# A change to a kernel

A Trainium2 kernel in raw Bass for eight cores. Each change is traced through the code before it is run; then its result is given, and at the end why.

## The inputs

From the reference program:

~~~python
kernel_name = 'mk_macaron_d1_jaxref_1024_568159'
def setup_inputs(seed: int = 0):
    np.random.seed(seed)
    _w = jnp.asarray
    def _L0_attn_setup():
        import jax, jax.numpy as jnp
        import numpy as np
        HEADS = 16
        DIM_HEAD = 64
        SCALE = DIM_HEAD ** (-0.5)
        EPS = 1e-05
        def layer_norm(x, gamma):
            mu = jnp.mean(x, axis=-1, keepdims=True)
            var = jnp.var(x, axis=-1, keepdims=True)
            return (x - mu) * jax.lax.rsqrt(var + EPS) * gamma
        key = jax.random.key(seed)
        ks = jax.random.split(key, 5)
        B, S, D = (2, 2048, 1024)
        x = jax.random.normal(ks[0], (B, S, D), dtype=jnp.float32)
        gamma = jnp.ones((D,), dtype=jnp.float32)
        Wq = jax.random.normal(ks[1], (D, HEADS * DIM_HEAD), dtype=jnp.float32) * D ** (-0.5)
        Wkv = jax.random.normal(ks[2], (D, 2 * DIM_HEAD), dtype=jnp.float32) * D ** (-0.5)
        Wo = jax.random.normal(ks[3], (HEADS * DIM_HEAD, D), dtype=jnp.float32) * (HEADS * DIM_HEAD) ** (-0.5)
        return {'x': x, 'gamma': gamma, 'Wq': Wq, 'Wkv': Wkv, 'Wo': Wo}
    _L0_attn_in = _L0_attn_setup()
    def _L0_ffn_setup():
        import jax, jax.numpy as jnp
        import numpy as np
        import math
        BETA = 0.9
        THRESHOLD = 1.0
        NUM_STEPS = 5
        ALPHA = 2.0
        @jax.custom_vjp
        def spike_fn(u):
            return (u > 0).astype(u.dtype)
        def _spike_fwd(u):
            return (spike_fn(u), u)
        def _spike_bwd(u, g):
            s = jnp.pi / 2.0 * ALPHA * u
            return (g * (ALPHA / 2.0) / (1.0 + s * s),)
        spike_fn.defvjp(_spike_fwd, _spike_bwd)
        key = jax.random.key(seed)
        k1, k2, k3 = jax.random.split(key, 3)
        n_embd = 1024
        x = jax.random.normal(k1, (4, 2048, n_embd), dtype=jnp.float32)
        W_fc = jax.random.normal(k2, (4 * n_embd, n_embd), dtype=jnp.float32) / math.sqrt(n_embd)
        W_proj = jax.random.normal(k3, (n_embd, 4 * n_embd), dtype=jnp.float32) / math.sqrt(4 * n_embd)
        return {'x': x, 'W_fc': W_fc, 'W_proj': W_proj}
    _L0_ffn_in = _L0_ffn_setup()
    _d = {
        "L0_attn_x": _L0_attn_in["x"],
        "L0_attn_gamma": _L0_attn_in["gamma"],
        "L0_attn_Wq": _L0_attn_in["Wq"],
        "L0_attn_Wkv": _L0_attn_in["Wkv"],
        "L0_attn_Wo": _L0_attn_in["Wo"],
        "L0_ffn_W_fc": _L0_ffn_in["W_fc"],
        "L0_ffn_W_proj": _L0_ffn_in["W_proj"],
    }
    _x0 = _d["L0_attn_x"]
    _d["L0_attn_x"] = jax.random.normal(jax.random.fold_in(jax.random.key(seed), 1), (8, 2048, 1024), dtype=_x0.dtype)
    del _x0
    return _d
~~~

## The kernel

This version passes the check below. Parts that the changes do not touch are left out, as marked.

~~~python
import contextlib
import math
import numpy as np
import concourse.bass as bass
import concourse.mybir as mybir
from concourse.bass_utils import run_bass_kernel_spmd
F32 = mybir.dt.float32
BF16 = mybir.dt.bfloat16
AF = mybir.ActivationFunctionType
ALU = mybir.AluOpType
AXX = mybir.AxisListType.X
THETA = (0.24419431388378143, 0.4639692008495331, 0.6861860156059265,
         0.9059608578681946, 1.083978533744812)
D = 1024
DC = 8
S = 2048
TB = 512
FF = 4096
FCN = 32
DH = 64
# ... lines 21 to 31 stand in the diff
UNITS = [(tb, pc, j) for tb in range(4) for pc in range(NP) for j in range(chunks_of(tb))]
UNIT = {key: u for u, key in enumerate(UNITS)}
UNITS_UPTO = [sum(NP * chunks_of(t) for t in range(tb)) for tb in range(5)]
DIAG = [u for u, (tb, pc, j) in enumerate(UNITS) if j >= 4 * tb]
DIAG_NO = {u: n for n, u in enumerate(DIAG)}
def first_col(u):
    tb, _, j = UNITS[u]
    return max(0, j - 4 * tb) * 128
def attention_slots(units):
    slots = []
    waiting = []
    scale = []
# ... lines 44 to 58 stand in the diff
            u = waiting[0][0]
            if at - waiting[0][1] < (AV_LAG + 1 if u in DIAG_NO else AV_LAG):
                break
            if UNITS[u][2] == 0 and at < free_from:
                break
            waiting.pop(0)
            slot.append(("AV", u))
# ... lines 66 to 72 left out
class Side:
    def __init__(self):
        self.steps = []
    def add(self, at, *steps):
        for step in steps:
            self.steps.append((at, len(self.steps), step))
    def weave(self, dense, base):
        todo = [(at + base, step) for at, _, step in sorted(self.steps)]
# ... lines 81 to 89 left out
STORED_FIRST = (4, 5, 6, 7)
# ... lines 91 to 96 left out
def up_pass(f, blocks, lead):
    chunks = fc_chunks(f, blocks[0])
    fcs = [(tb, 4 * g + k) for tb in blocks for g in chunks[:lead // 4] for k in range(4)]
# ... lines 100 to 105 stand in the diff
    dense = []
# ... lines 107 to 119 stand in the diff
            dense.append(steps)
    last = [("SPK", f, *tiles[-1], part) for part in range(3)] + [("SXS", name, *tiles[-1])]
    return dense, last
# ... lines 123 to 197 stand in the diff
        split = 1 + max(n for n, slot in enumerate(slots) if ("NMV", b, NP - 1) in slot)
        for slot in slots:
            if wo_at and at >= wo_at + 18 and not normed and begins_pair(slot):
                normed = True
                for dc in range(DC):
                    side.add(at + 0.75 * dc, ("CS", 2, b, dc))
                at += 8.0
# ... lines 205 to 207 left out
                for dc in range(DC):
                    side.add(apply_from + 1 + dc, ("AP", 2, b, dc), ("LX", 2, b + 1, dc))
                at += 4.0
            side.add(at, *slot)
            for step in slot:
                if step == ("NMV", b, NP - 1):
                    wo_at = 2 * math.ceil(at / 2) + 6.0
# ... lines 215 to 244 stand in the diff
        return ("o", step[2] // 4, step[1])
    return None
def with_weights(order):
    first, last = {}, {}
    for n, (_, step) in enumerate(order):
        c = chunk_of(step)
        if c is not None:
# ... lines 252 to 261 left out
    for at, (key, step) in enumerate(order):
        if at in ahead:
            out.append((key, ("WB", ahead[at])))
        out.append((key, step))
        out += [(key, ("WL", n)) for n in behind.get(at, ())]
    return out, seq
def writer_of(c):
    kind, i, use = c
    if kind in ("q", "o"):
        return kind, i, 0
    return kind, i, (0, 0 if kind == "fc" and i in STORED_FIRST else 1)
def from_f32(c):
    return c == writer_of(c) or c[0] in ("fc", "wp") and c[2] < writer_of(c)[2]
def written_back(c):
    return c == writer_of(c)
PLACED, CHUNKS = with_weights(tile_order())
ORDER = [step for _, step in PLACED]
SHIFT = {
    "ACT": {"CS": -3, "GQ": -2, "GN": 4},
    "DVE": {"CS": -3},
    "POOL": {"CS": -3, "WL": 2},
# ... lines 283 to 289 left out
def numbered(kind, key=lambda s: s[1:], only=lambda s: True):
# ... lines 291 to 299 left out
UP_NO = numbered("UP", lambda s: s[1:4], lambda s: s[4] == 1)
RELU_A = numbered("UP", lambda s: s[1:4], lambda s: s[4] == 1 and not relu_on_vector(*s[1:4]))
RELU_V = numbered("UP", lambda s: s[1:4], lambda s: s[4] == 1 and relu_on_vector(*s[1:4]))
DN_NO = numbered("DN", lambda s: s[1:4], lambda s: s[4] == 7)
CS_NO = numbered("CS")
FIN_NO = numbered("FIN")
AP_V = numbered("AP", only=lambda s: not subtract_on_pool(s))
AP_P = numbered("AP", only=lambda s: subtract_on_pool(s))
Q_NO = numbered("Q", lambda s: s[1:3], lambda s: s[3] == 1)
WO_NO = numbered("WO")
NM_NO = numbered("NMA")
SX_NO = {k: n - 1 for k, n in numbered("SXL").items()}
LN_SEQ = list(FIN_NO)
WB_NO = {}
for _s in ORDER:
# ... lines 315 to 320 left out
    kind = step[0]
# ... lines 322 to 327 left out
    if kind in ("KV", "VT"):
# ... lines 329 to 332 left out
def bank_table():
    bank, before = {}, {}
    held = [[None, -2], [None, -1]]
    for n, step in enumerate(ORDER):
        tile, begins, ends = tile_of(step)
        if begins:
# ... lines 339 to 341 left out
            before[tile] = held[b][0]
            held[b] = [tile, len(ORDER)]
        if ends:
# ... lines 345 to 350 stand in the diff
    nc = bass.Bass("TRN2", target_bir_lowering=False, dynamic_dma_scratch_size=4096)
    xin = nc.dram_tensor("xin", [D, S], F32, kind="ExternalInput").ap()
# ... lines 353 to 360 left out
    x1d = nc.dram_tensor("x1d", [D, S], F32, kind="Internal").ap()
# ... lines 362 to 369 left out
    AO = nc.alloc_sbuf_tensor("AO", [128, 2 * DC * 512], BF16)
    QS = nc.alloc_sbuf_tensor("QS", [128, 2 * NP * 512], BF16)
    PT = nc.alloc_sbuf_tensor("PT", [128, NPT * 1024], BF16)
# ... lines 373 to 375 left out
    VT = nc.alloc_sbuf_tensor("VT", [128, 512], BF16)
    LNX = nc.alloc_sbuf_tensor("LNX", [128, DC * 512], F32)
    SX = nc.alloc_sbuf_tensor("SX", [128, NSX * 512], F32)
    MU = nc.alloc_sbuf_tensor("MU", [128, 512], F32)
# ... lines 380 to 383 left out
    XB = nc.alloc_sbuf_tensor("XB", [128, 2 * 512], BF16)
    XQ = nc.alloc_sbuf_tensor("XQ", [128, 2 * 512], BF16)
    ACC = nc.alloc_sbuf_tensor("ACC", [128, 2 * 512], BF16)
# ... lines 387 to 390 left out
    SEL = nc.alloc_sbuf_tensor("SEL", [128, 240], BF16)
# ... lines 392 to 398 left out
    SPP = [nc.alloc_psum_tensor(f"sp{i}", [128, 1024], F32) for i in range(2)]
# ... lines 400 to 411 left out
    def xn_t(tb, dc):
        return XN[:, ((tb % 2) * DC + dc) * 512:((tb % 2) * DC + dc + 1) * 512]
    def ao_t(tb, dc, p0=0, pn=128):
        return AO[p0:p0 + pn, ((tb % 2) * DC + dc) * 512:((tb % 2) * DC + dc + 1) * 512]
    def q_t(tb, pc, o=0, p0=0, pn=128):
        return QS[p0:p0 + pn, ((tb % 2) * NP + pc) * 512 + o:((tb % 2) * NP + pc + 1) * 512]
    def p_t(u, hl, o):
        return PT[:, (u % NPT) * 1024 + hl * 512 + o:(u % NPT) * 1024 + hl * 512 + 512]
    def p_both(u, o, n):
        return PT[:, (u % NPT) * 1024:(u % NPT + 1) * 1024].rearrange(
            "p (h n) -> p h n", h=2)[:, :, o:o + n]
    def s_both(u, o):
        return SPP[u % 2][:, :].rearrange("p (h n) -> p h n", h=2)[:, :, o:512]
    def r2_t(tb):
# ... lines 426 to 431 stand in the diff
        return t[:, (n % 2) * 512:(n % 2 + 1) * 512]
    def x_tile(dram, tb, dc):
        return dram[dc * 128:(dc + 1) * 128, tb * 512:(tb + 1) * 512]
# ... lines 435 to 438 left out
    with contextlib.ExitStack() as stack:
        def sem(name):
            return stack.enter_context(nc.semaphore(name))
# ... lines 442 to 448 stand in the diff
        k_dup = [sem(f"k_dup{i}") for i in range(2)]
        v_const = sem("v_const")
        v_cs = sem("v_cs")
        p_cs = sem("p_cs")
        a_cs = sem("a_cs")
# ... lines 454 to 457 left out
        x2_out = [sem(f"x2_out{i}") for i in range(DC)]
# ... lines 459 to 461 left out
        v_ap = sem("v_ap")
        p_ap = sem("p_ap")
        t_up = sem("t_up")
# ... lines 465 to 467 left out
        t_dn = sem("t_dn")
        v_sp = sem("v_sp")
# ... lines 470 to 474 left out
        t_q = sem("t_q")
        v_q = sem("v_q")
        a_gs = sem("a_gs")
# ... lines 478 to 488 left out
        t_av = sem("t_av")
# ... lines 490 to 492 left out
        v_wo = sem("v_wo")
        def free_of(key):
            kind, at = key[0], key[1:]
# ... lines 496 to 499 left out
            if kind == "KV":
                return v_kv, 2 * (at[0] + 1)
            if kind == "VT":
                return v_vt, at[0] + 1
            if kind == "Q":
                return v_q, Q_NO[at]
            return v_wo, WO_NO[at]
# ... lines 507 to 517 stand in the diff
                     if from_f32(CHUNKS[k]) == from_f32(CHUNKS[n])]
            return (w_cast if from_f32(CHUNKS[n]) else w_in)[n % NW], 16 * len(alike)
        def chunk_back(n):
            return w_back[n % NW], 16 * WB_NO[n]
        def x_applied(ln, tb, dc):
# ... lines 523 to 530 stand in the diff
            n = FIN_NO[(ln, tb)] - 1
            return LN_SEQ[n - 1] if n else None
        def tensor_program(E):
            E.wait_ge(v_const, 1)
            for step in ORDER:
                kind = step[0]
                if kind == "CS":
                    _, ln, tb, dc = step
# ... lines 539 to 546 left out
                    if (ln, tb) in CAST_BY_VECTOR:
                        E.wait_ge(v_cs, CS_V[step[1:]])
                    else:
                        E.wait_ge(p_cs, CS_P[step[1:]])
                    E.matmul(OA[:], ONED[:], two(XB, n), start=(dc == 0), stop=(dc == DC - 1))
                    E.wait_ge(a_cs, n)
                    E.matmul(OB[:], ONED[:], two(XQ, n), start=(dc == 0),
                             stop=(dc == DC - 1)).then_inc(t_cs, 1)
                elif kind == "UP":
                    _, f, tb, fc, half = step
# ... lines 557 to 593 left out
                elif kind == "Q":
                    _, tb, oc, half = step
# ... lines 596 to 603 left out
                    for dc in range(4 * half, 4 * half + 4):
                        mm = E.matmul(bank[:], w_tile(n, dc * 512 + (oc % 4) * 128), ao_t(tb, dc),
                                      start=(dc == 0), stop=(dc == DC - 1))
                        if dc == DC - 1:
                            mm.then_inc(t_q, 1)
                elif kind == "VT":
# ... lines 610 to 612 left out
                    E.wait_ge(*free_of(G_BEFORE[("VT", tb)]))
# ... lines 614 to 620 left out
                elif kind == "GQ":
                    _, tb, pc = step
                    if pc == 0:
                        if tb:
                            E.wait_ge(v_gq, tb)
                        if steps_before(step, "AS"):
                            E.wait_ge(a_ex, steps_before(step, "AS"))
                    E.wait_ge(a_gs, tb * NP + pc + 1)
                    E.matmul(SPP[0][:, 0:512], SEL[:, 112 - 16 * pc:240 - 16 * pc], two(ACC, pc),
                             start=(pc == 0), stop=(pc == NP - 1)).then_inc(t_gq, 1)
                elif kind == "GK":
                    tb = step[1]
                    if tb:
                        E.wait_ge(v_gk, tb)
                    if steps_before(step, "AS"):
                        E.wait_ge(a_ex, steps_before(step, "AS"))
                    E.wait_ge(a_gk, tb + 1)
                    E.matmul(SPP[0][:, 512:1024], ONE[0:64, :], VT[0:64, :],
                             start=True, stop=True).then_inc(t_gk, 1)
                elif kind == "GF":
# ... lines 641 to 644 left out
                    if steps_before(step, "AS"):
                        E.wait_ge(a_ex, steps_before(step, "AS"))
                    E.matmul(SPP[1][:, 0:8], ONE[:], R8[:], start=True, stop=True).then_inc(t_gb, 1)
                elif kind == "AS":
                    u = step[1]
                    tb, pc, j = UNITS[u]
# ... lines 651 to 653 left out
                    if j == 0:
                        E.wait_ge(v_gp, steps_before(step, "GF"))
# ... lines 656 to 661 left out
                elif kind == "AV":
                    u = step[1]
                    tb, pc, j = UNITS[u]
# ... lines 665 to 674 left out
                    last = j == chunks_of(tb) - 1
# ... lines 676 to 691 left out
        def vector_program(E):
# ... lines 693 to 700 left out
            E.memset(SEL[:, 112:128], 1.0).then_inc(v_const, 1)
            for step in order_on("DVE"):
                kind = step[0]
                if kind == "CS" and step[1:3] in CAST_BY_VECTOR:
                    _, ln, tb, dc = step
                    n = CS_NO[step[1:]]
# ... lines 707 to 713 stand in the diff
                    E.wait_ge(a_mu, n)
                    if n > 1:
                        E.wait_ge(a_r, n - 1)
                        done = sum(1 for k in LN_SEQ[:n - 1] if k[0] == 1)
                        if done:
                            E.wait_ge(a_t2, done)
# ... lines 720 to 723 left out
                elif kind == "AP" and step[1] == 1 and not subtract_on_pool(step):
                    _, ln, tb, dc = step
                    if dc == 0:
# ... lines 727 to 733 stand in the diff
                    if dc == 0:
                        E.wait_ge(a_mu, FIN_NO[(ln, tb)])
# ... lines 736 to 742 stand in the diff
                    if relu_on_vector(f, tb, fc):
                        E.wait_ge(t_up, UP_NO[(f, tb, fc)])
                        E.tensor_scalar_max(h, g_bank(("UP", f, tb, fc))[:], 0.0).then_inc(v_rl, 1)
                        E.drain()
                    else:
                        E.wait_ge(a_rl, RELU_A[(f, tb, fc)])
                    E.tensor_mul(h, h, h).then_inc(v_h, 1)
                elif kind == "YC":
                    _, f, tb, dc = step
                    E.wait_ge(t_dn, DN_NO[(f, tb, dc)])
                    E.wait_ge(a_r, FIN_NO[(2 * f, tb)])
                    E.tensor_mul(Y[:], g_bank(("DN", f, tb, dc))[:], r2_t(tb)).then_inc(v_y, 1)
                    E.drain()
                elif kind == "SPK":
                    _, f, tb, dc, part = step
                    n = DN_NO[(f, tb, dc)]
                    y = Y[:]
                    acc = two(ACC, n)
                    if part == 0:
                        E.tensor_single_scalar(acc, y, THETA[0], ALU.is_ge)
                        E.drain()
                        E.scalar_tensor_tensor(acc, y, THETA[1], acc, ALU.is_ge, ALU.add)
                        E.drain()
                    elif part == 1:
                        E.scalar_tensor_tensor(acc, y, THETA[2], acc, ALU.is_ge, ALU.add)
                        E.drain()
# ... lines 769 to 779 stand in the diff
                    n = CHUNK_NO[("q", half, sb)]
                    E.wait_ge(*chunk_in(n))
                    E.wait_ge(c_in, 48)
                    for dc in range(DC):
# ... lines 784 to 787 left out
                elif kind == "KV":
# ... lines 789 to 791 left out
                    E.wait_ge(a_r, FIN_NO[(1, tb)])
                    E.tensor_mul(KT[0:64, tb * 512:(tb + 1) * 512], bank[0:64, :],
                                 RR[0:64, :]).then_inc(v_kv, 1)
                    E.tensor_mul(VT[64:128, :], bank[64:128, :], RR[64:128, :]).then_inc(v_kv, 1)
                elif kind == "VT":
                    tb = step[1]
                    E.wait_ge(t_vt, tb + 1)
                    E.tensor_copy(
                        VA[:, tb * 512:(tb + 1) * 512].rearrange("p (c n) -> p c n", n=128)[:, :, 64:128],
                        g_bank(("VT", tb))[:, 0:256].rearrange("p (c n) -> p c n", n=64)).then_inc(v_vt, 1)
                elif kind == "Q" and step[3] == 1:
                    _, tb, oc, _ = step
# ... lines 804 to 808 left out
                    E.tensor_mul(q_t(tb, oc), g_bank(("Q", tb, oc))[:], T2[:]).then_inc(v_q, 1)
                elif kind == "GK":
                    tb = step[1]
                    E.wait_ge(t_gk, tb + 1)
                    E.reduce_max(KM[:, tb:tb + 1], SPP[0][:, 512:1024], axis=AXX).then_inc(v_gk, 1)
# ... lines 814 to 827 left out
                elif kind == "NMV":
                    _, tb, pc = step
                    n = NM_NO[(tb, pc)]
                    E.wait_ge(a_nm, 3 * n)
                    E.wait_ge(t_q, Q_NO[(tb, NP - 1)])
                    E.tensor_mul(ao_t(tb, pc, 0, 64), OA[0:64, :], T2[0:64, :]).then_inc(v_nm, 1)
                    E.tensor_mul(ao_t(tb, pc, 64, 64), OB[64:128, :], T2[64:128, :]).then_inc(v_nm, 1)
# ... lines 835 to 841 stand in the diff
            E.wait_ge(v_const, 1)
            lns = 0
            for step in order_on("ACT"):
                kind = step[0]
                if kind == "CS":
                    _, ln, tb, dc = step
                    n = CS_NO[step[1:]]
# ... lines 849 to 855 stand in the diff
                    before = ln_before(ln, tb)
                    E.wait_ge(t_cs, 8 * n)
                    if before is not None:
                        E.wait_ge(*x_applied(*before, DC - 2))
                        E.wait_ge(*x_applied(*before, DC - 1))
                    E.activation(MU[:], OA[:], AF.Copy).then_inc(a_mu, 1)
                elif kind == "RST":
                    _, ln, tb = step
                    n = FIN_NO[(ln, tb)]
                    before = ln_before(ln, tb)
# ... lines 866 to 868 left out
                    if ln == 2:
                        E.wait_ge(v_y, DN_NO[(0, tb, DC - 1)])
# ... lines 871 to 874 left out
                    E.activation(r, r, AF.Exp, scale=-0.5 if ln == 1 else -1.0).then_inc(a_r, 1)
                    if ln == 1:
                        if tb:
                            E.wait_ge(v_q, Q_NO[(tb - 1, NP - 1)])
# ... lines 879 to 886 left out
                elif kind == "UP" and step[4] == 1:
                    _, f, tb, fc, _ = step
                    if relu_on_vector(f, tb, fc):
                        continue
                    E.wait_ge(t_up, UP_NO[(f, tb, fc)])
                    E.activation(h_t(tb, fc), g_bank(("UP", f, tb, fc))[:], AF.Relu).then_inc(a_rl, 1)
                elif kind == "GK":
# ... lines 894 to 897 left out
                    E.activation(VT[0:64, :], KT[0:64, tb * 512:(tb + 1) * 512],
                                 AF.Square).then_inc(a_gk, 1)
                elif kind == "GQ":
                    _, tb, pc = step
                    n = tb * NP + pc
                    E.wait_ge(v_q, Q_NO[(tb, pc)])
                    if n >= 2:
                        E.wait_ge(t_gq, n - 1)
                    E.activation(two(ACC, pc), q_t(tb, pc), AF.Square).then_inc(a_gs, 1)
                elif kind == "GN":
                    tb = step[1]
                    ncb = NCB[:, tb * 8:(tb + 1) * 8]
                    E.wait_ge(v_gp, tb + 1)
                    E.activation(ncb, PR[:], AF.Ln).then_inc(a_gp, 1)
# ... lines 912 to 915 left out
                elif kind == "AS":
                    u = step[1]
                    tb, pc, j = UNITS[u]
                    o = first_col(u)
# ... lines 920 to 925 stand in the diff
                                 bias=NCB[:, tb * 8 + pc:tb * 8 + pc + 1]).then_inc(a_ex, 1)
                elif kind == "NMA":
                    _, tb, pc = step
                    n = NM_NO[(tb, pc)]
                    E.wait_ge(t_av, UNIT[(tb, pc, chunks_of(tb) - 1)] + 1)
                    E.wait_ge(v_q, Q_NO[(2 * (tb // 2) + 1, NP - 1)])
# ... lines 932 to 937 left out
        def sync_program(E):
            for step in order_on("SP"):
# ... lines 940 to 954 stand in the diff
                    if i >= NSX:
                        E.wait_ge(sx_out[i % NSX], 16 * (i // NSX))
                    if stage == "F2":
                        E.wait_ge(x2_out[dc], 16 * (tb + 1))
                    E.dma_start(out=sx_t(i), in_=x_tile(xin if stage == "F1" else x2d, tb,
                                                        dc)).then_inc(sx_in[i % NSX], 16)
                elif kind == "XS":
                    _, tb, dc = step
                    E.wait_ge(v_wo, WO_NO[(tb, dc)])
# ... lines 964 to 969 stand in the diff
                        dst = x1d
                    else:
                        E.wait_ge(v_sp, DN_NO[(1, tb, dc)])
                        dst = xout
                    E.dma_start(out=x_tile(dst, tb, dc), in_=sx_t(i)).then_inc(sx_out[i % NSX], 16)
                elif kind == "KV":
# ... lines 976 to 979 left out
                elif kind == "WB":
# ... lines 981 to 984 left out
                    else:
                        E.wait_ge(*chunk_in(n))
                    E.dma_start(out=dram_pieces({"fc": fc16, "wp": wp16, "q": wq16, "o": wo16}[c], i),
                                in_=w_slot(n)).then_inc(w_back[n % NW], 16)
                elif kind == "WL" and not from_f32(CHUNKS[step[1]]):
                    n = step[1]
                    c, i, use = CHUNKS[n]
# ... lines 992 to 999 left out
            for i in range(NSX):
                E.wait_ge(sx_out[i], 16 * len([k for k in SX_NO.values() if k % NSX == i]))
        def gpsimd_program(E):
            E.dma_start(out=GAM[:], in_=gamd).then_inc(c_in, 16)
            for step in order_on("POOL"):
                kind = step[0]
                if kind == "WL" and from_f32(CHUNKS[step[1]]):
# ... lines 1007 to 1015 stand in the diff
                        E.wait_ge(*chunk_back(n - NW))
                    E.dma_start(out=w_slot(n),
                                in_=dram_pieces({"fc": wfc, "wp": wpj, "q": wq, "o": wo}[c], i)).then_inc(w_cast[n % NW], 16)
# ... lines 1019 to 1021 left out
                elif kind == "CS" and step[1:3] not in CAST_BY_VECTOR:
                    _, ln, tb, dc = step
                    n = CS_NO[step[1:]]
# ... lines 1025 to 1038 stand in the diff
                    E.wait_ge(a_ex, u + 1)
                    E.wait_ge(c_in, 48)
                    E.tensor_tensor(p_both(u, o, 128), p_both(u, o, 128),
# ... lines 1042 to 1055 left out
def make_inputs(x, gamma, Wq, Wkv, Wo, W_fc, W_proj):
# ... lines 1057 to 1065 left out
    at = np.arange(128)
# ... lines 1067 to 1083 left out
~~~

## The check

Each version is built for the chip and then run in the instruction-level simulator with its race detector on. The run must end, and the outputs must be finite and agree with the reference within bounds. A version can fail by a data race, a semaphore race, a deadlock, NaN or inf, wrong values, a read of memory that it has not written, or a refusal by the build. The simulator fills memory that was never written with NaN and refuses most reads of bytes that still belong to an earlier tile.

## Change 1, to the kernel above

~~~diff
--- before.py
+++ after.py
@@ -21,11 +21,14 @@
 NP = 8
 EPS = 1e-5
 NW = 4
-NPT = 6
+NPT = 8
 NSX = 3
 PIECE = 1024
 PIECES = 4096 // PIECE
 AV_LAG = 2
+FIRST_LEAD = 8
+FIRST_AT = 3
+TOGETHER = 2
 NM_LAG = 2
 def chunks_of(tb):
     return 4 * tb + 4
@@ -44,15 +47,19 @@
     free_from = 0
     todo = list(units)
     at = 0
+    next_scores = 0
     while todo or waiting or scale:
         at += 1
         slot = [("NMV", *pair) for pair, since in scale if at - since >= NM_LAG]
         if slot:
             free_from = at + 1
             scale = []
-        if todo and len(waiting) < NPT:
-            waiting.append((todo.pop(0), at))
-            slot.append(("AS", waiting[-1][0]))
+        if todo and len(waiting) + TOGETHER <= NPT and at >= next_scores:
+            for u in todo[:TOGETHER]:
+                waiting.append((u, at))
+                slot.append(("AS", u))
+            todo = todo[TOGETHER:]
+            next_scores = at + TOGETHER
         for _ in range(2):
             if not waiting or scale:
                 break
@@ -100,6 +107,8 @@
     for g in chunks[lead // 4:]:
         fcs += [(tb, fc) for tb in blocks for fc in range(4 * g, 4 * g + 4)]
     return [[("UP", f, tb, fc, half)] for tb, fc in fcs for half in (0, 1)]
+def on_chip(f, tb):
+    return f == 0 and tb < 2
 def down_pass(f, blocks):
     name = "F1" if f == 0 else "F2"
     tiles = [(tb, dc) for dc in range(DC) for tb in blocks]
@@ -107,13 +116,13 @@
     for i, (tb, dc) in enumerate(tiles):
         for e in range(8):
             steps = [("DN", f, tb, dc, e)]
-            if i == 0 and e == 0:
+            if i == 0 and e == 0 and not on_chip(f, tb):
                 steps = [("SXL", name, *tiles[0]), ("SXL", name, *tiles[1])] + steps
             if i > 0 and e in (1, 3, 5):
                 steps.append(("SPK", f, *tiles[i - 1], e // 2))
                 if e == 5:
                     steps.append(("SXS", name, *tiles[i - 1]))
-            if e == 6 and i + 2 < len(tiles):
+            if e == 6 and i + 2 < len(tiles) and not on_chip(f, tb):
                 steps.append(("SXL", name, *tiles[i + 2]))
             if e == 7:
                 steps.append(("YC", f, tb, dc))
@@ -123,75 +132,90 @@
 def tile_order():
     head = [("LX", 0, 0, dc) for dc in range(DC)]
     head += [("CS", 0, 0, dc) for dc in range(DC)] + [("FIN", 0, 0), ("RST", 0, 0)]
+    head += [("LX", 0, 1, dc) for dc in range(DC)]
     head += [("AP", 0, 0, dc) for dc in range(DC)]
-    head += [("LX", 0, 1, dc) for dc in range(DC)]
     side = Side()
     for dc in range(DC):
-        side.add(2 * (dc // 2) + 2, ("CS", 0, 1, dc))
-        side.add(dc // 2 + 12, ("AP", 0, 1, dc))
-        side.add(17, ("LX", 0, 2, dc))
-    side.add(9, ("FIN", 0, 1))
-    side.add(12, ("RST", 0, 1))
+        side.add(FIRST_AT + 2 * (dc // 2), ("CS", 0, 1, dc))
+        side.add(FIRST_AT + 10 + dc // 2, ("AP", 0, 1, dc))
+        side.add(60 + dc, ("LX", 0, 2, dc))
+    side.add(FIRST_AT + 7, ("FIN", 0, 1))
+    side.add(FIRST_AT + 10, ("RST", 0, 1))
     for dc in range(DC):
         side.add(136 + 2 * (dc // 2), ("CS", 0, 2, dc))
         side.add(147 + 4 * dc, ("AP", 0, 2, dc), ("LX", 0, 3, dc))
-        side.add(180 + 2 * (dc // 2), ("CS", 0, 3, dc))
-        side.add(191 + 4 * dc, ("AP", 0, 3, dc))
+        side.add(188 + 2 * (dc // 2), ("CS", 0, 3, dc))
+        side.add(199 + 4 * dc, ("AP", 0, 3, dc))
     side.add(143, ("FIN", 0, 2))
     side.add(146, ("RST", 0, 2))
-    side.add(187, ("FIN", 0, 3))
-    side.add(190, ("RST", 0, 3))
+    side.add(195, ("FIN", 0, 3))
+    side.add(198, ("RST", 0, 3))
     down, last = down_pass(0, (0, 1))
-    dense = up_pass(0, (0, 1), 8) + down
-    for dc in range(6):
-        side.add(192 + 8 * dc, ("LX", 1, 0, dc))
-        side.add(240 + 2 * dc, ("CS", 1, 0, dc))
+    dense = up_pass(0, (0, 1), FIRST_LEAD) + down
+    for dc in range(7):
+        side.add(max(204, 128 + 16 * dc + 17), ("CS", 1, 0, dc))
     order = [(-100, step) for step in head] + side.weave(dense, 0)
     dense = []
-    for f, blocks, lead in ((0, (2, 3), 0), (1, (0, 1), 4), (1, (2,), 0), (1, (3,), 0)):
-        first = up_pass(f, blocks, lead)
-        first[0] += last
-        dense += first
-        down, last = down_pass(f, blocks)
-        dense += down
+    for f, blocks, lead, parts in ((0, (2, 3), 0, ((2,), (3,))), (1, (0, 1), 4, ((0, 1),)),
+                                   (1, (2,), 0, ((2,),)), (1, (3,), 0, ((3,),))):
+        for n, first in enumerate(up_pass(f, blocks, lead)):
+            dense.append(first + (last if n == 0 else []))
+        for k, part in enumerate(parts):
+            down, tail = down_pass(f, part)
+            if k:
+                down[0] += last
+            last = tail
+            dense += down
     side = Side()
-    for sb, until, then in ((0, 130, 200), (1, 195, 330)):
+    for sb, until, then in ((0, 125, 198), (1, 190, 330)):
         base = 256 * sb
         b = 2 * sb
-        if sb:
-            for dc in range(6):
-                side.add(base - 22 + dc, ("LX", 1, b, dc))
-                side.add(base - 14 + 2 * dc, ("CS", 1, b, dc))
-        side.add(base + 6, ("LX", 1, b, 6), ("LX", 1, b, 7))
-        side.add(base + 13, ("CS", 1, b, 6), ("CS", 1, b, 7), ("FIN", 1, b))
-        side.add(base + 16, ("RST", 1, b))
+        if sb == 0:
+            kv = base + 13
+            side.add(base + 3, ("CS", 1, b, 7), ("FIN", 1, b))
+            side.add(base + 5, ("RST", 1, b))
+            for dc in range(DC):
+                side.add(base + 4, ("AP", 1, b, dc))
+        else:
+            kv = wo_at + 30
+            for dc in range(DC):
+                side.add(wo_at - 1, ("LX", 1, b, dc))
+                side.add(wo_at + 8 + dc, ("CS", 1, b, dc))
+                side.add(wo_at + 18, ("AP", 1, b, dc))
+            side.add(wo_at + 16, ("FIN", 1, b))
+            side.add(wo_at + 19, ("RST", 1, b))
+            for dc in range(DC):
+                side.add(max(base - 20 + dc, base - 64 + 8 * dc + 17), ("LX", 1, b + 1, dc))
+        if sb == 0:
+            side.add(base + 6, ("GW", 0, 0), ("GW", 0, 1))
+        side.add(kv, ("KV", b))
+        for oc in range(8):
+            side.add(kv + 2 + 2 * (oc - oc // 3), ("Q", b, oc, 0), ("Q", b, oc, 1))
+            if oc >= 2:
+                side.add(kv + 2 + 2 * (oc - oc // 3), ("GQ", b, oc - 2))
+        side.add(kv + 4, ("GK", b), ("VT", b))
+        side.add(kv + 16, ("GQ", b, 6), ("GQ", b, 7), ("GR", b))
+        side.add(kv + 19, ("GF", b), ("GN", b))
+        fin = kv + 16 if sb == 0 else base + 14
+        for oc in range(8):
+            side.add(fin - 11 + 1.25 * oc if sb == 0 or oc < 6 else fin - 2, ("CS", 1, b + 1, oc))
+        side.add(fin, ("FIN", 1, b + 1))
+        side.add(fin + 3, ("RST", 1, b + 1))
         for dc in range(DC):
-            side.add(base + 15, ("AP", 1, b, dc))
-            side.add(base + 14 + dc, ("LX", 1, b + 1, dc))
-        if sb == 0:
-            side.add(base + 18, ("GW", 0, 0), ("GW", 0, 1))
-        side.add(base + 26, ("KV", b))
+            side.add(fin + 2, ("AP", 1, b + 1, dc))
+            if sb:
+                side.add(fin + 1 + dc, ("LX", 2, b, dc))
+        kv = fin + 12
+        side.add(kv, ("KV", b + 1))
         for oc in range(8):
-            side.add(base + 28 + 2 * (oc - oc // 3), ("Q", b, oc, 0), ("Q", b, oc, 1))
+            side.add(kv + 2 + 2 * (oc - oc // 3), ("Q", b + 1, oc, 0), ("Q", b + 1, oc, 1))
             if oc >= 2:
-                side.add(base + 28 + 2 * (oc - oc // 3), ("GQ", b, oc - 2))
-            side.add(base + 31 + 1.25 * oc, ("CS", 1, b + 1, oc))
-        side.add(base + 30, ("GK", b), ("VT", b))
-        side.add(base + 42, ("GQ", b, 6), ("GQ", b, 7), ("GR", b), ("FIN", 1, b + 1))
-        side.add(base + 45, ("GF", b), ("GN", b))
-        side.add(base + 45, ("RST", 1, b + 1))
-        for dc in range(DC):
-            side.add(base + 44, ("AP", 1, b + 1, dc))
-            side.add(base + 43 + dc, ("LX", 2, b, dc))
-        side.add(base + 54, ("KV", b + 1))
-        for oc in range(8):
-            side.add(base + 56 + 2 * (oc - oc // 3), ("Q", b + 1, oc, 0), ("Q", b + 1, oc, 1))
-            if oc >= 2:
-                side.add(base + 56 + 2 * (oc - oc // 3), ("GQ", b + 1, oc - 2))
-        side.add(base + 58, ("GK", b + 1), ("VT", b + 1))
-        side.add(base + 68, ("GQ", b + 1, 6), ("GQ", b + 1, 7), ("GR", b + 1))
-        side.add(base + 71, ("GF", b + 1), ("GN", b + 1))
-        at = base + 72.0
+                side.add(kv + 2 + 2 * (oc - oc // 3), ("GQ", b + 1, oc - 2))
+        side.add(kv + 4, ("GK", b + 1), ("VT", b + 1))
+        side.add(kv + 14, ("GQ", b + 1, 6), ("GQ", b + 1, 7), ("GR", b + 1))
+        side.add(kv + 17, ("GF", b + 1), ("GN", b + 1))
+        begin = kv + 18.0 - base
+        at = base + begin
         wo_at = None
         normed = False
         slots = attention_slots(range(UNITS_UPTO[b], UNITS_UPTO[b + 2]))
@@ -215,30 +239,33 @@
                     for dc in range(DC):
                         side.add(wo_at + 2 * dc, ("WO", b, dc), ("XS", b, dc))
             if wo_at is None:
-                at += (until - 72.0) / split
+                at += (until - begin) / split
             else:
                 at += (then - until - 12.0) / (len(slots) - split)
         wo_at = 2 * math.ceil(at / 2) + 2.0
         for dc in range(DC):
             side.add(wo_at + 2 * dc, ("WO", b + 1, dc), ("XS", b + 1, dc))
-            side.add(wo_at + 2 * dc + 5, ("CS", 2, b + 1, dc))
-        side.add(wo_at + 21, ("FIN", 2, b + 1))
-        side.add(wo_at + 24, ("RST", 2, b + 1))
+            side.add(wo_at + (19 + dc if sb == 0 else 2 * dc + 5), ("CS", 2, b + 1, dc))
+        done = wo_at + (28 if sb == 0 else 21)
+        side.add(done, ("FIN", 2, b + 1))
+        side.add(done + 3, ("RST", 2, b + 1))
         for dc in range(DC):
-            side.add(wo_at + 25 + dc / 2, ("AP", 2, b + 1, dc))
+            side.add(done + 4 + dc / 2, ("AP", 2, b + 1, dc))
     return order + side.weave(dense, 256) + [(2000, step) for step in last]
-def group_of(f, tb):
-    return tb // 2 if f == 0 or tb < 2 else tb - 1
-def blocks_of(f, group):
-    return [tb for tb in range(4) if group_of(f, tb) == group]
+def group_of(kind, f, tb):
+    if kind == "fc" and f == 0:
+        return tb // 2
+    return max(0, tb - 1)
+def blocks_of(kind, f, group):
+    return [tb for tb in range(4) if group_of(kind, f, tb) == group]
 def chunk_of(step):
     kind = step[0]
     if kind == "UP":
-        return ("fc", step[3] // 4, (step[1], group_of(step[1], step[2])))
+        return ("fc", step[3] // 4, (step[1], group_of("fc", step[1], step[2])))
     if kind == "DN":
-        return ("wp", step[3], (step[1], group_of(step[1], step[2])))
+        return ("wp", step[3], (step[1], group_of("wp", step[1], step[2])))
     if kind == "Q":
-        return ("q", step[2] // 4, step[1] // 2)
+        return ("q", step[2] // 4, max(0, step[1] - 1))
     if kind == "GW":
         return ("q", step[2], step[1])
     if kind == "WO":
@@ -345,6 +372,17 @@
             held[bank[tile]][1] = n
     return bank, before
 G_BANK, G_BEFORE = bank_table()
+def home_of(ln, tb):
+    if ln == 0:
+        return ("LNX", "AO", "QS", "QS")[tb]
+    return "PT" if ln == 1 and tb in (1, 2) else "LNX"
+def made_on_chip(ln, tb):
+    return ln == 2 and tb == 0 or ln == 1 and tb < 2
+LX_NO = {}
+for _s in ORDER:
+    if _s[0] == "LX":
+        LX_NO[_s[1:]] = 1 + sum(1 for k in LX_NO if k[2] == _s[3] and home_of(*k[:2]) == home_of(*_s[1:3]))
+HOME_BEFORE = {(0, 3): (0, 2), (2, 1): (2, 0), (1, 3): (2, 1), (2, 2): (1, 3), (2, 3): (2, 2)}
 def steps_before(at_step, kind):
     return sum(1 for s in ORDER[:ORDER.index(at_step)] if s[0] == kind)
 def build_program():
@@ -426,6 +464,12 @@
         return R2[:, tb * 512:(tb + 1) * 512]
     def lnx_t(dc):
         return LNX[:, dc * 512:(dc + 1) * 512]
+    def x_t(ln, tb, dc):
+        home = home_of(ln, tb)
+        if home == "LNX":
+            return lnx_t(dc)
+        room = {"AO": AO, "QS": QS, "PT": PT}[home]
+        return room[:, dc * 1024:(dc + 1) * 1024].bitcast(F32)
     def sx_t(i):
         return SX[:, (i % NSX) * 512:(i % NSX + 1) * 512]
     def two(t, n):
@@ -442,7 +486,8 @@
         w_cast = [sem(f"w_cast{i}") for i in range(NW)]
         w_in = [sem(f"w_in{i}") for i in range(NW)]
         w_back = [sem(f"w_back{i}") for i in range(NW)]
-        lx_in = [sem(f"lx_in{i}") for i in range(DC)]
+        x_in = {home: [sem(f"x_in_{home}{i}") for i in range(DC)] for home in ("LNX", "AO", "QS", "PT")}
+        x1_out = [sem(f"x1_out{i}") for i in range(DC)]
         sx_in = [sem(f"sx_in{i}") for i in range(NSX)]
         sx_out = [sem(f"sx_out{i}") for i in range(NSX)]
         c_in = sem("c_in")
@@ -507,11 +552,11 @@
         def last_read_of(n):
             kind, i, use = CHUNKS[n]
             if kind == "fc":
-                return t_up, max(UP_NO[(use[0], tb, 4 * i + k)] for tb in blocks_of(*use) for k in range(4))
+                return t_up, max(UP_NO[(use[0], tb, 4 * i + k)] for tb in blocks_of(kind, *use) for k in range(4))
             if kind == "wp":
-                return t_dn, max(DN_NO[(use[0], tb, i)] for tb in blocks_of(*use))
+                return t_dn, max(DN_NO[(use[0], tb, i)] for tb in blocks_of(kind, *use))
             if kind == "q":
-                return t_q, max(Q_NO[(2 * use + t, 4 * i + k)] for t in (0, 1) for k in range(4))
+                return t_q, max(Q_NO[(tb, 4 * i + k)] for tb in blocks_of("q", 0, use) for k in range(4))
             return t_wo, max(WO_NO[(use, 4 * i + k)] for k in range(4))
         def chunk_in(n):
             alike = [k for k in range(n % NW, n + 1, NW)
@@ -523,8 +568,16 @@
             at = (ln, tb, dc)
             return (p_ap, AP_P[at]) if at in AP_P else (v_ap, AP_V[at])
         def x_ready(ln, tb, dc):
-            return (v_wo, WO_NO[(tb, dc)]) if ln == 2 else (lx_in[dc], 16 * FIN_NO[(ln, tb)])
+            if ln == 2:
+                return v_wo, WO_NO[(tb, dc)]
+            if made_on_chip(ln, tb):
+                return v_sp, DN_NO[(0, tb, dc)]
+            return x_loaded(ln, tb, dc)
+        def x_loaded(ln, tb, dc):
+            return x_in[home_of(ln, tb)][dc], 16 * LX_NO[(ln, tb, dc)]
         def stored(stage, tb, dc):
+            if stage == "F1" and tb == 1:
+                return x1_out[dc], 16
             i = SX_NO[(stage, tb, dc)]
             return sx_out[i % NSX], 16 * (i // NSX + 1)
         def ln_before(ln, tb):
@@ -707,7 +760,7 @@
                     E.wait_ge(*x_ready(ln, tb, dc))
                     if n > 2:
                         E.wait_ge(t_cs, n - 2)
-                    E.tensor_copy(two(XB, n), lnx_t(dc)).then_inc(v_cs, 1)
+                    E.tensor_copy(two(XB, n), x_t(ln, tb, dc)).then_inc(v_cs, 1)
                 elif kind == "FIN":
                     _, ln, tb = step
                     n = FIN_NO[(ln, tb)]
@@ -727,7 +780,7 @@
                         E.wait_ge(a_mu, FIN_NO[(ln, tb)])
                         if tb >= 2:
                             E.wait_ge(t_wo, WO_NO[(tb - 2, DC - 1)])
-                    E.tensor_sub(ao_t(tb, dc), lnx_t(dc), MU[:]).then_inc(v_ap, 1)
+                    E.tensor_sub(ao_t(tb, dc), x_t(ln, tb, dc), MU[:]).then_inc(v_ap, 1)
                 elif kind == "AP" and step[1] != 1:
                     _, ln, tb, dc = step
                     k = 2 * ln + tb if ln == 2 else tb
@@ -736,7 +789,7 @@
                         if k >= 2:
                             use = (k - 2) // 4, (k - 2) % 4
                             E.wait_ge(t_up, UP_NO[use + (last_fc(*use),)])
-                    E.tensor_sub(xn_t(tb, dc), lnx_t(dc), MU[:]).then_inc(v_ap, 1)
+                    E.tensor_sub(xn_t(tb, dc), x_t(ln, tb, dc), MU[:]).then_inc(v_ap, 1)
                 elif kind == "UP" and step[4] == 1:
                     _, f, tb, fc, _ = step
                     h = h_t(tb, fc)
@@ -769,11 +822,15 @@
                         E.scalar_tensor_tensor(acc, y, THETA[3], acc, ALU.is_ge, ALU.add)
                         E.drain()
                     else:
-                        i = SX_NO[("F1" if f == 0 else "F2", tb, dc)]
                         E.scalar_tensor_tensor(acc, y, THETA[4], acc, ALU.is_ge, ALU.add)
                         E.drain()
-                        E.wait_ge(sx_in[i % NSX], 16 * (i // NSX + 1))
-                        E.scalar_tensor_tensor(sx_t(i), acc, 0.1, sx_t(i),
+                        if on_chip(f, tb):
+                            old, new = x_t(0, tb, dc), x_t(1, tb, dc)
+                        else:
+                            i = SX_NO[("F1" if f == 0 else "F2", tb, dc)]
+                            E.wait_ge(sx_in[i % NSX], 16 * (i // NSX + 1))
+                            old = new = sx_t(i)
+                        E.scalar_tensor_tensor(new, acc, 0.1, old,
                                                ALU.mult, ALU.add).then_inc(v_sp, 1)
                 elif kind == "GW":
                     _, sb, half = step
@@ -835,7 +892,10 @@
                 elif kind == "WO":
                     _, tb, dc = step
                     E.wait_ge(t_wo, WO_NO[(tb, dc)])
-                    E.wait_ge(lx_in[dc], 16 * FIN_NO[(2, tb)])
+                    if made_on_chip(2, tb):
+                        E.wait_ge(*x_applied(1, tb, dc))
+                    else:
+                        E.wait_ge(*x_loaded(2, tb, dc))
                     E.tensor_add(lnx_t(dc), g_bank(("WO", tb, dc))[:], lnx_t(dc)).then_inc(v_wo, 1)
         def scalar_program(E):
             E.preload_act_table_set("natural_log_exp_and_others")
@@ -849,7 +909,7 @@
                     E.wait_ge(*x_ready(ln, tb, dc))
                     if n > 2:
                         E.wait_ge(t_cs, n - 2)
-                    E.activation(two(XQ, n), lnx_t(dc), AF.Square).then_inc(a_cs, 1)
+                    E.activation(two(XQ, n), x_t(ln, tb, dc), AF.Square).then_inc(a_cs, 1)
                 elif kind == "FIN":
                     _, ln, tb = step
                     n = FIN_NO[(ln, tb)]
@@ -920,6 +980,12 @@
                     if j == 0:
                         E.wait_ge(a_gp, 3 * (tb + 1))
                     E.wait_ge(t_s, u + 1)
+                    if u == 0:
+                        for dc in range(DC):
+                            E.wait_ge(x1_out[dc], 16)
+                    if u in (0, UNITS_UPTO[2]):
+                        E.wait_ge(*x_applied(1, 1 if u == 0 else 2, DC - 2))
+                        E.wait_ge(*x_applied(1, 1 if u == 0 else 2, DC - 1))
                     if u >= NPT:
                         E.wait_ge(t_av, u - NPT + 1)
                     E.activation(p_both(u, o, 512 - o), s_both(u, o), AF.Exp,
@@ -940,15 +1006,19 @@
                 kind = step[0]
                 if kind == "LX":
                     _, ln, tb, dc = step
-                    before = ln_before(ln, tb)
-                    if before is not None:
+                    if (ln, tb) == (0, 1) and dc == 0:
+                        E.wait_ge(*chunk_in(0))
+                    if (ln, tb) == (1, 2) and dc == 0:
+                        E.wait_ge(t_av, UNITS_UPTO[2])
+                    if (ln, tb) in HOME_BEFORE:
+                        before = HOME_BEFORE[(ln, tb)]
                         E.wait_ge(*x_applied(*before, dc))
                         if before[0] == 2:
                             E.wait_ge(x2_out[dc], 16 * (before[1] + 1))
                     if ln:
                         E.wait_ge(*stored("F1", tb, dc))
-                    E.dma_start(out=lnx_t(dc),
-                                in_=x_tile(x1d if ln else xin, tb, dc)).then_inc(lx_in[dc], 16)
+                    E.dma_start(out=x_t(ln, tb, dc),
+                                in_=x_tile(x1d if ln else xin, tb, dc)).then_inc(x_in[home_of(ln, tb)][dc], 16)
                 elif kind == "SXL":
                     _, stage, tb, dc = step
                     i = SX_NO[step[1:]]
@@ -964,6 +1034,12 @@
                     E.dma_start(out=x_tile(x2d, tb, dc), in_=lnx_t(dc)).then_inc(x2_out[dc], 16)
                 elif kind == "SXS":
                     _, stage, tb, dc = step
+                    if stage == "F1" and on_chip(0, tb):
+                        if tb == 1:
+                            E.wait_ge(v_sp, DN_NO[(0, tb, dc)])
+                            E.dma_start(out=x_tile(x1d, tb, dc),
+                                        in_=x_t(1, tb, dc)).then_inc(x1_out[dc], 16)
+                        continue
                     i = SX_NO[step[1:]]
                     if stage == "F1":
                         E.wait_ge(v_sp, DN_NO[(0, tb, dc)])
@@ -1007,9 +1083,9 @@
                     n = step[1]
                     c, i, _ = CHUNKS[n]
                     if n < 2:
-                        E.wait_ge(lx_in[4 * n + 3], 16)
+                        E.wait_ge(x_in["LNX"][4 * n + 3], 16)
                     elif n < NW:
-                        E.wait_ge(*chunk_in(n - 2))
+                        E.wait_ge(x_in["AO"][2 * n - 1], 16)
                     else:
                         E.wait_ge(*last_read_of(n - NW))
                     if n - NW in WB_NO:
@@ -1025,14 +1101,16 @@
                     E.wait_ge(*x_ready(ln, tb, dc))
                     if n > 2:
                         E.wait_ge(t_cs, n - 2)
-                    E.tensor_copy(two(XB, n), lnx_t(dc)).then_inc(p_cs, 1)
+                    E.tensor_copy(two(XB, n), x_t(ln, tb, dc)).then_inc(p_cs, 1)
                 elif kind == "AP" and subtract_on_pool(step):
                     _, ln, tb, dc = step
                     if dc == 1:
                         E.wait_ge(a_mu, FIN_NO[(ln, tb)])
                     if dc == 1 and tb >= 2:
                         E.wait_ge(t_wo, WO_NO[(tb - 2, DC - 1)])
-                    E.tensor_tensor(ao_t(tb, dc), lnx_t(dc), MU[:], ALU.subtract).then_inc(p_ap, 1)
+                    if dc == 1 and tb == 0:
+                        E.wait_ge(v_sp, DN_NO[(0, 1, DC - 1)])
+                    E.tensor_tensor(ao_t(tb, dc), x_t(ln, tb, dc), MU[:], ALU.subtract).then_inc(p_ap, 1)
                 elif kind == "AS" and step[1] in DIAG_NO:
                     u = step[1]
                     o = first_col(u)
~~~

### Trace

1. Hunks in order.
 - Constants: `NPT` 6→8; `FIRST_LEAD`, `FIRST_AT`, `TOGETHER` are added. PT grows by 4 KiB per partition.
 - `attention_slots`: scores are issued in pairs.
 - `on_chip`, `down_pass`: block 0 and 1 tiles of the first FFN lose their SXL steps.
 - `tile_order`: all side positions move; the down pass of blocks 2 and 3 splits into two.
 - `group_of`, `chunk_of`: new weight groups for wp and q.
 - `home_of`, `made_on_chip`, `LX_NO`, `HOME_BEFORE`, `x_t`: x blocks live in LNX, AO, QS or PT.
 - Semaphores: `x_in` per home and `x1_out` replace `lx_in`.
 - DVE: CS, AP, SPK and WO use `x_t`. ACT: CS uses `x_t`, and AS gets new waits. SP: LX and SXS change. POOL: the first loads, CS and AP change.

2. Shapes of the aliases. AO has 2·8·512 = 8192 bf16 columns, QS 2·8·512 = 8192, PT 8·1024 = 8192. `room[:, dc * 1024:(dc + 1) * 1024].bitcast(F32)` gives 512 fp32 for each of 8 dc, so dc = 7 ends at 8192. All three fit exactly.

3. Is old x still present at SPK? Block 0: LNX is loaded once by LX(0,0) and its next loader is LX(2,1), so `old` and `new` are the same tile in place. Block 1: `old` is AO and `new` is PT. AO is next written by AP(1,0). On POOL that write waits `v_sp, DN_NO[(0, 1, DC - 1)]`; on DVE the last SPK sits at 256 and the AP at 260, and the SPK reads of the AO half that this AP overwrites are followed by the `E.drain()` calls of later YC and SPK steps. Closed.

4. PT as a home. PT holds x1 block 1 until the store and AP have read it. Unit 0 waits all eight `x1_out` and `x_applied(1, 1, 6)` and `7`. LX(1,2) waits `t_av, UNITS_UPTO[2]` = 8·4 + 8·8 = 96, so every AV has read PT. Unit 96 waits `x_applied(1, 2, ...)`. Closed.

5. QS as a home. LX(0,3) waits `x_applied(0, 2, dc)`; its count is `16 * LX_NO` = 32 on `x_in["QS"]`. Q's first write is on DVE after AP(0,3) on DVE, with the `E.drain()` calls of YC and SPK steps between them. LNX loads run (0,0), (2,1), (1,3), (2,2), (2,3), and each later one names in `HOME_BEFORE` the block that LNX held before it. Counts match the load order.

6. Startup. SP waits `chunk_in(0)` before LX(0,1). Chunk 0 waits `x_in["LNX"][3]`, which precedes it on SP. Chunks 2 and 3 wait AO tiles 3 and 5, after chunk 0. No cycle.

7. SX ring after the split. Block 2 takes i = 0..7, block 3 takes 8..15. SXL i = 9 waits `sx_out[0]` ≥ 48, that is i = 0, 3, 6, and SXS(2,6) precedes it. SXL i = 10 waits the store of i = 7, which `down[0] += last` puts at the start of block 3's pass. No cycle.

8. Weight groups. q uses are now [0,1], [2], [3], and `last_read_of` follows them through `blocks_of`; wp of f = 0 has three uses, of which (0,2) comes after the write-back use (0,1). The copy-back waits are in left-out lines and decide nothing here.

9. Positions in the second weave (dense index from 0). Up pass of blocks 2, 3: 32·2·2 = 128 steps. Down of block 2: 128..191. Down of block 3: 192..255. Attention of sb = 0: `kv` = 13, `fin` = 29, second `kv` = 41, `begin` = 59. `at` runs from 59 to 125, then gains 198−125−12 = 61 plus 8 plus 4, ending near 198. So `wo_at` ≈ 200, and for sb = 1 `kv = wo_at + 30` ≈ 230. The Q and GQ steps of block 2 therefore fall at 232..246, inside block 3's down pass. Before the change they began at base + 28 = 284, inside an up pass.

10. What do GQ and SPK share? ACT in GQ: `E.activation(two(ACC, pc), q_t(tb, pc), AF.Square).then_inc(a_gs, 1)`. PE reads `two(ACC, pc)`. DVE in SPK: `acc = two(ACC, n)`, then `E.tensor_single_scalar(acc, y, THETA[0], ALU.is_ge)` and in-place updates through part 2. Both use the two halves of the single ACC. Before the change, SPK ran only in down passes plus `last`, away from GQ.

11. Numbers. Block 3's tile dc = 5 occupies 232..239; its SPK parts run at 241, 243, 245. `DN_NO[(0,3,5)]` = 16 + 8 + 6 = 30, half 0. GQ(2,4) also uses half 0: its step is oc = 6, at 232 + 2·(6−2) = 240. GQ(2,6), half 0, is at 246.

12. Does a wait order them? ACT's GQ(2,4) waits `v_q, Q_NO[(2, 4)]`, whose DVE multiply is at 238, before the SPK, and `t_gq, n - 1` with n = 20, that is 19, the matmul of pc = 2. Neither follows the SPK. In the other direction, SPK parts 0 to 2 contain no wait on `a_gs` or `t_gq`; their one DMA wait is `sx_in`. SPK comes after YC on DVE, and YC waits `t_dn` from DN(0,3,5,7) at 239. That does order the PE reads for pc = 0, 1, 2 (236..238) ahead of the SPK, but the reads for pc = 4 at 240 and pc = 6 at 246 come after it on PE.

13. Is pc = 6 ordered by something else? Its square waits `v_q, Q_NO[(2, 6)]`, multiplied at 240, and `t_gq` for pc = 4. Neither waits for SPK part 2 at 245. So ACT may write half 0 while DVE is building the spike count there, and DVE may overwrite squares before PE sums them. The Trainium skill's overview says engines run in parallel and synchronize only through semaphores. A `wo_at` of 202 moves GQ by 2 and leaves the same overlap: pc = 4 at 242, SPK at 241..245.

14. Other shared tiles. `RR`, with its `a_r` counts, follows LN order (1,2), (2,1), (1,3), and `r` for ln = 2 is R2, so RR survives. CS groups on OA and OB do not interleave: (1,2) at 208..215, FIN at 216; (2,1) from 219. Nothing worse appears.

15. The aliases and rings hold by their waits. The fault is ACC: moving the Q and GQ steps of block 2 into a spiking pass leaves ACT and PE against DVE on one half with no semaphore. The missing order is there on every schedule, and wrong values would be only its consequence. The forecast is a data race on ACC.

Verdict before the run: it fails with a data race (chance of passing: 6 in 100).

### Result

The version failed with a data race.

~~~text
RaceCondition: Single-core race (core 0)
READ(ACC) without proper synchronization with prior op WRITE(ACC) which is Activation instruction #404, but this READ is only synchronized with Activation instructions through #402.
Prior Instruction I-11701 : ACT Activation out=[dt.bfloat16@ACC_set+512:[[1024, 128], [1, 512]]] in=[dt.bfloat16@QS_set+512:[[8192, 128], [1, 512]], 0, 1, 0] func=ActivationFunctionType.Square  update:S[a_gs]++1
Current Instruction I-9551 : DVE TensorScalarPtr out=[dt.bfloat16@ACC_set+512:[[1024, 128], [1, 512]]] in=[dt.float32@Y_set:[[512, 128], [1, 512]], 0.6861860156059265, dt.bfloat16@ACC_set+512:[[1024, 128], [1, 512]]] op0=AluOpType.is_ge reverse0=False op1=AluOpType.add reverse1=False apply_transpose=False is_tensor_scalar_addr=False is_scalar_tensor_tensor=True is_tensor_tensor_scan=False negate_second_output=False 
~~~

## Trying a fix

Steps 10 to 13 found this fault. `ACC_set+512` is half 1, so the message shows its odd-tile twin: ACT square #404 against SPK part 1 (0.686 is `THETA[2]`), ordered only through #402. Block 2's squares need another home; PT is idle between `AP(1,2)` and unit 96.

~~~diff
--- before.py
+++ after.py
@@ -475,4 +475,6 @@
     def two(t, n):
         return t[:, (n % 2) * 512:(n % 2 + 1) * 512]
+    def sq_t(tb, pc):
+        return two(PT if tb == 2 else ACC, pc)
     def x_tile(dram, tb, dc):
         return dram[dc * 128:(dc + 1) * 128, tb * 512:(tb + 1) * 512]
@@ -680,5 +682,5 @@
                             E.wait_ge(a_ex, steps_before(step, "AS"))
                     E.wait_ge(a_gs, tb * NP + pc + 1)
-                    E.matmul(SPP[0][:, 0:512], SEL[:, 112 - 16 * pc:240 - 16 * pc], two(ACC, pc),
+                    E.matmul(SPP[0][:, 0:512], SEL[:, 112 - 16 * pc:240 - 16 * pc], sq_t(tb, pc),
                              start=(pc == 0), stop=(pc == NP - 1)).then_inc(t_gq, 1)
                 elif kind == "GK":
@@ -964,5 +966,5 @@
                     if n >= 2:
                         E.wait_ge(t_gq, n - 1)
-                    E.activation(two(ACC, pc), q_t(tb, pc), AF.Square).then_inc(a_gs, 1)
+                    E.activation(sq_t(tb, pc), q_t(tb, pc), AF.Square).then_inc(a_gs, 1)
                 elif kind == "GN":
                     tb = step[1]
~~~

Block 2's squares no longer touch ACC. The wait on `v_q` follows the Q matmuls, which need every `AP(1,2)`, so x in PT has been read. Unit 96 rewrites slot 0 only after `t_s`, behind the GQ matmuls in PE order. No space or count changes. The risk is a second fault hidden behind this one, in T2, the LNX reloads or left-out waits of the new schedule; that keeps the odds moderate. Chance of passing: 66 in 100.

The patched version passed the check.

The run bears out the cause: with block 2's squares in PT the ACC race is gone and no other fault shows. This is a cure that adds no wait and gives up no part of the change. It was not run on a chip. The forecast's "which need every `AP(1,2)`" rests on left-out waits before the KV and Q matmuls, a likely guess. No other printed place shows the slip: block 3's squares start near 286, after the last SPK of the first FFN.

## Why change 1 failed

The rule comes from the code and a skill page: engines that share a scratch half need waits that order their accesses, and ACT and DVE have none here that orders the square against the later spike parts.

Before the change the two uses of ACC stood in different passes: block 2's Q and GQ steps began at 284, in an up pass. Now `Q(2,1)` falls at 234 and `GQ(2,1)` at 236, and ACT shifts GQ by -2. Tile (3,4), `DN_NO` 29, is built in the same half by parts at 233, 235 and 237, so that pair is the likely one. The square waits for `v_q` and an old `t_gq`; part 1 waits for neither `a_gs` nor `t_gq`.

A chip could be harmed: the overview skill page says engines synchronize only through semaphores, so squares could enter spike counts. Not run.

The trace in hindsight. Step 1 is false on two points: the DVE's `WO` still uses `lnx_t(dc)`, not `x_t`, and only its waits change; and not all side positions move, for the CS, FIN, RST and AP steps of `(0, 2)` stay at 136, 143, 146 and 147. The verdict rests on neither. Steps 10 to 13 decided it. They followed half 0 only, with `DN_NO[(0,3,5)]` = 30 against pc = 4 and 6, while the run reported half 1, a pair not examined. The printed ACT shift of GQ by -2 was left unused. The half-0 pairs stay unreported by the run, though the patched version removes them by the same move to PT. Step 8 left the copy-back waits open, and step 9's positions rest on the partly left-out `weave`.

To carry over. When a change moves steps to new positions in a woven order, list every scratch tile those steps share with the pass they now fall in, and check both halves for a chain of semaphore waits and queue order that orders the engines' accesses.
